# A change to a kernel

A Trainium2 kernel in raw Bass. Each change is traced through the code before it is run; then its result is given, and at the end why.

## The inputs

From the reference program:

~~~python
kernel_name = 'mk_decoder_preln_d4_seqx_r8_0bc415'
~~~

The reference program's inputs, by name, type and shape:

~~~text
x: float32 [8, 56, 128]
ctx_1024: float32 [8, 1500, 128]
mask_BxS2_ik0: int32 [8, 1500]
L0_attn_in_proj_w: float32 [384, 128]
L0_attn_in_proj_b: float32 [384]
L0_attn_out_w: float32 [128, 128]
L0_attn_out_b: float32 [128]
L0_attn_lin1_w: float32 [512, 128]
L0_attn_lin1_b: float32 [512]
L0_attn_lin2_w: float32 [128, 512]
L0_attn_lin2_b: float32 [128]
L0_attn_ln1_g: float32 [128]
L0_attn_ln1_b: float32 [128]
L0_attn_ln2_g: float32 [128]
L0_attn_ln2_b: float32 [128]
L0_xattn_Wq: float32 [128, 128]
L0_xattn_Wkv: float32 [256, 128]
L0_xattn_Wout: float32 [128, 128]
L0_ffn_ln_g: float32 [128]
L0_ffn_ln_b: float32 [128]
L0_ffn_Wq: float32 [128, 1024]
L0_ffn_Wk: float32 [128, 1024]
L0_ffn_Wv: float32 [128, 1024]
L0_ffn_q_scale: float32 [16, 1, 64]
L0_ffn_k_scale: float32 [16, 1, 64]
L0_ffn_Wo: float32 [1024, 128]
L0_ffn_gate_w: float32 [128, 8]
L0_ffn_gate_b: float32 [8]
L0_ffn_w1: float32 [8, 128, 512]
L0_ffn_b1: float32 [8, 512]
L0_ffn_w2: float32 [8, 512, 128]
L0_ffn_b2: float32 [8, 128]
L1_attn_norm1_w: float32 [128]
L1_attn_Wq: float32 [128, 128]
L1_attn_Wk: float32 [128, 128]
L1_attn_Wv: float32 [128, 128]
L1_attn_beta_w: float32 [128, 1]
L1_attn_beta_b: float32 [1]
L1_attn_Wo: float32 [128, 128]
L1_attn_alpha_logit: float32 [128]
L1_attn_norm2_w: float32 [128]
L1_attn_w_gate: float32 [128, 256]
L1_attn_w_up: float32 [128, 256]
L1_attn_w_down: float32 [256, 128]
L1_ffn_Wg: float32 [128, 8]
L1_ffn_W1: float32 [8, 128, 512]
L1_ffn_b1: float32 [8, 512]
L1_ffn_W2: float32 [8, 512, 128]
L1_ffn_b2: float32 [8, 128]
L2_attn_w_norm: float32 [128]
L2_attn_W_in: float32 [512, 128]
L2_attn_W_dt: float32 [256, 256]
L2_attn_b_dt: float32 [256]
L2_attn_W_out: float32 [128, 256]
L2_xattn_q_w: float32 [128, 128]
L2_xattn_q_b: float32 [128]
L2_xattn_k_w: float32 [128, 128]
L2_xattn_k_b: float32 [128]
L2_xattn_v_w: float32 [128, 128]
L2_xattn_v_b: float32 [128]
L2_ffn_weight: float32 [128, 128]
L3_attn_time_decay: float32 [64]
L3_attn_time_first: float32 [64]
L3_attn_W_key: float32 [64, 128]
L3_attn_W_value: float32 [64, 128]
L3_attn_W_output: float32 [128, 64]
L3_attn_W_shift: float32 [128, 128]
L3_attn_shift_gate: float32 [128]
L3_attn_ln_w: float32 [128]
L3_attn_ln_b: float32 [128]
L3_xattn_Wq: float32 [128, 128]
L3_xattn_bq: float32 [128]
L3_xattn_Wk: float32 [128, 128]
L3_xattn_bk: float32 [128]
L3_xattn_Wv: float32 [128, 128]
L3_xattn_bv: float32 [128]
L3_xattn_Wo: float32 [128, 128]
L3_xattn_bo: float32 [128]
L3_ffn_router: float32 [128, 8]
L3_ffn_experts_gate: float32 [8, 128, 64]
L3_ffn_experts_up: float32 [8, 128, 64]
L3_ffn_experts_down: float32 [8, 64, 128]
L3_ffn_shared_gate: float32 [128, 128]
L3_ffn_shared_up: float32 [128, 128]
L3_ffn_shared_down: float32 [128, 128]
~~~

## The kernel

This version passes the check below. Parts that the changes do not touch are left out, as marked.

~~~python
import concourse.bass as bass
from concourse import mybir
from contextlib import ExitStack
import math
import numpy as np
B, S, D = 8, 56, 128
T = B * S
SK = 1500
KP, KJ = 125, 12
E, F = 8, 512
FC = F // 128
TT, NT = 112, 4
# ... lines 13 to 52 left out
BIG0 = [("wq", 1024), ("wk", 1024), ("wv", 1024), ("wo", 1024), ("w1", E * F), ("w2", E * F)]
NBIG = sum(n for _, n in BIG0)
XL = [
    dict(name="l0x", hd=16, G=4, R=32, K1=128, K2=128, halves=1, rope=True, scale=0.25, valid=0),
    dict(name="l2x", hd=8, G=8, R=16, K1=65, K2=97, halves=2, rope=False, scale=1 / math.sqrt(8), valid=1),
    dict(name="l3x", hd=8, G=8, R=16, K1=65, K2=97, halves=2, rope=False, scale=8 ** -0.5, valid=2),
# ... lines 59 to 98 left out
def build(nc, small, big0, big1, ctx, mrow, mcol, rope, out, scratch):
# ... lines 100 to 104 left out
    with es:
# ... lines 106 to 108 left out
        def sem(name):
            if name not in made:
                made[name] = es.enter_context(nc.semaphore(name))
            return made[name]
# ... lines 113 to 121 left out
        def wb(name, a, n):
            return WB[:, BAT[name] + a:BAT[name] + a + n]
        X = w("x")
        IDN = w("ident")
        Y = sb("Y", [128, T])
        Z = sb("Z", [128, T])
# ... lines 128 to 130 left out
        KS = sb("KS", [128, 2, 12000 + 288], f16)
        KS32 = KS[:, :, :].rearrange("p a n -> p (a n)").bitcast(f32)
        R = sb("R", [128, 2 * KJ * D + 2 * SK + SK])
        CT = R[0:KP, 0:2 * KJ * D].rearrange("p (a j d) -> p a j d", a=2, j=KJ)
        KHL = R[:, 2 * KJ * D:2 * KJ * D + 2 * SK].bitcast(f16).rearrange(
            "p (a h n) -> p a h n", a=2, h=2)
        CTH = R[:, 2 * KJ * D + 2 * SK:].bitcast(f16).rearrange("p (h n) -> p h n", h=2)
# ... lines 138 to 155 left out
        PS = es.enter_context(nc.psum_tensor("PS", [128, 8, 512], f32))
# ... lines 157 to 160 left out
        def bank(n, cols=T, p=128):
            return PS[0:p, n, 0:cols]
# ... lines 163 to 176 left out
        V, A, G, PE = nc.vector, nc.scalar, nc.gpsimd, nc.tensor
        def mm(out_, l, r, start=True, stop=True, skip=False):
            return PE.matmul(out_, l, r, start=start, stop=stop, skip_group_check=skip)
# ... lines 180 to 194 left out
        def norm_act(act, name, src, eps, ready=None):
# ... lines 196 to 207 left out
            for h in range(2):
                act.wait_ge(sem("act_chain"), logs[h])
                A.activation(half(RS, h), half(RS, h), ACT.Exp, scale=-0.5).then_inc(sem("rstd_ready"), 1)
# ... lines 211 to 234 left out
        q0, k0, v0 = R[:, 0:T], R[:, T:2 * T], R[0:S, 2 * T:2 * T + 1024]
        QB = R[:, 1920:1920 + 1792].rearrange("p (a n) -> p a n", a=2)
        SM = R[:, 3712:3712 + 1792].rearrange("p (a n) -> p a n", a=2)
        VN = Z[0:S, 0:256].rearrange("p (a n) -> p a n", a=2)
        OG = R[0:S, 1920:1920 + 1024]
        H4 = R[:, 0:4 * T].rearrange("p (f t) -> p f t", f=FC)
        M16 = OM[0:S, 0, 0, 0:16]
        D16 = OM[0:S, 0, 0, 16:32]
        def l0a_pe(pe):
# ... lines 244 to 271 left out
            for b in range(B):
                last = PE.transpose(PS[:, 4, b * S:(b + 1) * S], OG[:, b * 128:(b + 1) * 128], IDN[0:S, 0:S])
            last.then_inc(sem("l0a_ot"), 1)
            pe.wait_ge(sem("l0a_a"), 1)
            mm(bank(5), w("l0a_out"), R[:, 4000:4000 + T]).then_inc(sem("l0a_o"), 1)
# ... lines 277 to 285 left out
        def l0a_act(act):
# ... lines 287 to 290 left out
            A.activation(v0.rearrange("p (a n) -> p a n", a=2), PS[0:S, 4:6, :], ACT.Copy).then_inc(sem("l0a_kv"), 1)
            for b in range(B):
                act.wait_ge(sem("l0a_less"), b + 1)
                A.activation(SM[0:S, b % 2, :], SM[0:S, b % 2, :], ACT.Exp).then_inc(sem("l0a_exp"), 1)
# ... lines 295 to 310 left out
        MROW = KS32[0:8, 0:SK].bitcast(i32)
        R16 = KS[0:8, 1, 0:2 * SK].rearrange("p (v k) -> p v k", v=2)
        KT32 = VA[:, 0, 0:2 * B * KJ].bitcast(i32)
        def masks_dve(dve):
            V.tensor_copy(IDH[:, :], IDN)
# ... lines 316 to 322 left out
        def l0a_dve(dve):
# ... lines 324 to 351 left out
            V.tensor_scalar(R[:, 4000:4000 + T], bank(4), 1 / math.sqrt(S), None, ALU.mult).then_inc(sem("l0a_a"), 1)
# ... lines 353 to 380 left out
        CTX = R[:, 0:2 * SK].bitcast(f16).rearrange("p (a h k) -> p a h k", a=2, h=2)
# ... lines 382 to 418 left out
        def x_sp(sp, L):
# ... lines 420 to 425 left out
            def stack_k(i, u, b, half):
# ... lines 427 to 429 left out
                for n in range(4):
                    sp.dma_start(ks(cfg, u)[cfg["R"] * n:cfg["R"] * (n + 1), g0:g0 + gs, :],
                                 kscr[u, :, n % 2, :].rearrange("(g p) n -> p g n", p=cfg["R"])[:, g0:g0 + gs, :]
# ... lines 433 to 436 left out
            def step(i, u, b, has_d, has_c, has_b):
# ... lines 438 to 450 left out
                if has_c:
# ... lines 452 to 454 left out
                    for h in range(2):
                        for n in range(4):
                            r0 = cfg["R"] * n + cfg["hd"] * h
# ... lines 458 to 493 left out
        def x_pe(pe, L, ahead=False):
# ... lines 495 to 506 left out
            def step(i, u, b, has_d, has_c, has_b):
# ... lines 508 to 516 left out
                def short(kind, c):
# ... lines 518 to 530 left out
                    elif kind == "T":
                        if c == 0:
                            pe.wait_ge(sem(f"ctx_in{u2}"), dma_at(L, i2, C_DMAS))
                        for k in range(4):
                            last = PE.transpose(PS[:, n, k * KP:(k + 1) * KP], CT[:, u2, 4 * c + k, :], IDN[0:KP, 0:KP])
                        last.then_inc(sem("t_ready"), 1)
                        before[n] = [(sem("t_copied"), THREE.at(L, b + 2, c + 1))]
                    elif kind in "KR":
# ... lines 539 to 548 left out
                        done = 2 * c + (kind == "R") + 1 if cfg["rope"] else c + 1
# ... lines 550 to 623 left out
        def x_act(act, L, ahead=False):
# ... lines 625 to 629 left out
            def step(i, u, b, has_d, has_c, has_b):
                i1, u1 = later(i, u, 1)
                i2, u2 = later(i, u, 2)
                for scores, maxima, other in slots(cfg):
                    if has_d:
                        for m in scores:
                            act.wait_ge(sem("s_ready"), UNITS.at(L, b, m + 1 + CLEAR))
                            act.wait_ge(sem("p_ready"), UNITS.at(L, b, m - 3 + 4))
                            A.activation(PH[:, m % 4, :, 0:S],
                                         PS[0:KP, score_bank(m), 0:T].rearrange("p (h t) -> p h t", h=8), ACT.Exp)
                            act.wait_ge(*low_done(L, b, m - 2))
                            A.activation(PR[m % 2][0:KP, :], PS[0:KP, score_bank(m), 0:T], ACT.Exp
                                         ).then_inc(sem("e_ready"), 1)
                    for kind, c in other:
                        if kind == "V" and has_c:
                            act.wait_ge(sem("v_ready"), THREE.at(L, b + 1, c + 1))
                            v, high, low = v_halves(cfg, banks[kind, c], u1, c)
                            A.activation(high, v, ACT.Copy).then_inc(sem("v_high"), 1)
                        if kind == "T" and has_b:
# ... lines 649 to 652 left out
                            A.activation(CTH[:, 0, c * 500:(c + 1) * 500], PS[:, banks[kind, c], 0:500], ACT.Copy
# ... lines 654 to 660 left out
                        if kind == "G" and has_b:
                            act.wait_ge(sem("g_ready"), ONE.at(L, b + 3))
                            A.activation(GC[:, one(b + 2), :], PS[:, one(banks[kind, c]), 0:128], ACT.Copy
                                         ).then_inc(sem("g_copied"), 1)
                        if kind == "SH" and has_c:
                            act.wait_ge(sem("sh_ready"), SHIFTS.at(L, b + 1, c + 1))
                            row = SR[96:97, u1, :] if cfg["rope"] else QS[96:97, u1, c * 512:(c + 1) * 512]
                            A.activation(row, PS[96:97, banks[kind, c], :], ACT.Copy).then_inc(sem("sh_copied"), 1)
# ... lines 669 to 673 left out
        def x_dve(dve, L, ahead=False):
# ... lines 675 to 694 left out
            def step(i, u, b, has_d, has_c, has_b):
                i1, u1 = later(i, u, 1)
                i2, u2 = later(i, u, 2)
                for scores, maxima, other in slots(cfg):
# ... lines 699 to 707 left out
                    for kind, c in other:
# ... lines 709 to 726 left out
                        if kind in "KR" and has_b:
                            src = PS[:, banks[kind, c], 0:500]
                            if cfg["rope"]:
                                r = int(kind == "R")
# ... lines 731 to 777 left out
        def x_pool(pool, L):
            cfg = XL[L]
            if L == 1:
                pool.wait_ge(*x_is(6))
                for u in range(2):
                    link(pool, "pool_chain", G.memset(KS32[64:128, u * 6144:u * 6144 + 4 * SK], 0.0))
                    link(pool, "pool_chain", G.memset(KS32[96:97, u * 6144:u * 6144 + 4 * SK], ONE_ONE))
# ... lines 785 to 812 left out
        def l0x_end_pe(pe):
            pe.wait_ge(sem("f_copied"), folds(0, B + 1))
            mm(bank(2), w("l0x_out"), AO[:, 1:, :]).then_inc(sem("x_out"), 1)
        def l0x_end_dve(dve):
            dve.wait_ge(sem("x_out"), 1)
            V.tensor_tensor(X, X, bank(2), ALU.add).then_inc(sem("x_ready"), 1)
        CF = sb("CF", [8, T])
        HR = KS32[:, 4096:4096 + 3 * T].rearrange("p (a t) -> p a t", a=3)
        TK = sb("TK", [TT, 12, NT, 8])
        TI = sb("TI", [TT, NT, 8], u32)
        TS = sb("TS", [TT, 8, NT])
        ROUTER_AT = {"l0f": 1, "l1f": 2, "l3f": 3}
        MOE_AT = {"l0f": 0, "l1f": 1}
        def moe_pe(pe, nm, hin):
            pe.wait_ge(sem("router_cf"), ROUTER_AT[nm])
            def coefficients(e):
                if e >= 2:
                    pe.wait_ge(sem("moe_hg"), (MOE_AT[nm] * E + e - 1) * FC)
                mm(bank(e % 2), bc(w("ident", e, 1, 8), 8, 128), CF[:, :]).then_inc(sem("moe_bc"), 1)
            def down(m):
                pe.wait_ge(sem("moe_hg"), MOE_AT[nm] * E * FC + m + 1)
                mm(bank(6), wb("w2", m * 128, 128), HR[:, m % 3, :], m == 0, False).then_inc(sem("moe_dn"), 1)
            for m in range(E * FC):
                if m % FC == 0:
                    coefficients(m // FC)
                if m >= 4:
                    pe.wait_ge(sem("moe_hid"), MOE_AT[nm] * E * FC + m - 3)
                mm(bank(2 + m % 4), wb("w1", m * 128, 128), hin).then_inc(sem("moe_up"), 1)
                if m >= 2:
                    down(m - 2)
            down(E * FC - 2)
            down(E * FC - 1)
            mm(bank(6), w(nm + "_b2", 0, 128, 8), CF[:, :], False, True).then_inc(sem("moe_sum"), 1)
        def moe_act(act, nm, func):
            for m in range(E * FC):
                act.wait_ge(sem("moe_up"), MOE_AT[nm] * E * FC + m + 1)
                if m >= 3:
                    act.wait_ge(sem("moe_dn"), MOE_AT[nm] * E * FC + m - 2)
                A.activation(HR[:, m % 3, :], bank(2 + m % 4), func, bias=w(nm + "_b1", m, 1)
                             ).then_inc(sem("moe_hid"), 1)
        def moe_dve(dve, nm):
            for m in range(E * FC):
                if m % FC == 0:
                    dve.wait_ge(sem("moe_bc"), MOE_AT[nm] * E + m // FC + 1)
                dve.wait_ge(sem("moe_hid"), MOE_AT[nm] * E * FC + m + 1)
                V.tensor_tensor(HR[:, m % 3, :], HR[:, m % 3, :], bank(m // FC % 2), ALU.mult
                                ).then_inc(sem("moe_hg"), 1)
        def router_pe(pe, nm, hin, weights, bias=None):
            for j in range(NT):
                dst = PS[0:TT, 7, j * 8:(j + 1) * 8]
                last = mm(dst, hin[:, j * TT:(j + 1) * TT], w(weights), True, bias is None)
                if bias is not None:
                    last = mm(dst, w("ones", 0, TT, 1), w(bias, 0, 8, 1), False, True)
            last.then_inc(sem("router_logits"), 1)
        def to_experts_pe(pe, nm, mats):
            pe.wait_ge(sem("router_route"), ROUTER_AT[nm])
            for k, n in enumerate(mats):
                for j in range(NT):
                    last = PE.transpose(PS[0:8, 2 + k, j * TT:(j + 1) * TT], TK[:, n, j, :], IDN[0:TT, 0:TT])
            last.then_inc(sem("router_byexp"), 1)
        def col(k):
            return bc(TS[:, k, :].unsqueeze(2), TT, NT, 8)
        def softmax_dve(dve, nm, top=False):
            dve.wait_ge(sem("router_logits"), ROUTER_AT[nm])
            link(dve, "dve_chain", V.tensor_copy(TK[:, 0], PS[0:TT, 7, 0:32].rearrange("p (j e) -> p j e", j=NT)))
            link(dve, "dve_chain", V.tensor_reduce(TS[:, 0, :], TK[:, 0], AX.X, ALU.max))
            V.tensor_tensor(TK[:, 1], TK[:, 0], col(0), ALU.subtract).then_inc(sem("router_gless"), 1)
            if top:
                for j in range(NT):
                    link(dve, "dve_chain", V.max(TK[:, 4, j, :], TK[:, 0, j, :]))
                    link(dve, "dve_chain", V.max_index(TI[:, j, :], TK[:, 4, j, :], TK[:, 0, j, :]))
                link(dve, "dve_chain", V.tensor_copy(TK[:, 5], TI[:, :, :]))
                for k in range(2):
                    link(dve, "dve_chain", V.tensor_tensor(
                        TK[:, 2 + k], bc(w("iota", p=TT).unsqueeze(1), TT, NT, 8),
                        bc(TK[:, 5, :, k:k + 1], TT, NT, 8), ALU.is_equal))
            dve.wait_ge(sem("router_gexp"), ROUTER_AT[nm])
            link(dve, "dve_chain", V.tensor_reduce(TS[:, 1, :], TK[:, 1], AX.X, ALU.add))
            link(dve, "dve_chain", V.reciprocal(TS[:, 1, :], TS[:, 1, :]))
        def softmax_act(act, nm):
# ... lines 893 to 905 stand in the diff
            normed(pe, "l0f_1")
            pe.wait_ge(sem("big0_in"), 96)
            def squares(m):
                pe.wait_ge(sem("l0f_sq"), m + 1)
                if m >= 2:
                    pe.wait_ge(sem("l0f_rs"), m - 1)
                mm(bank(4 + m % 2), w("half"), RQ[:, m % 4, :]).then_inc(sem("l0f_ss"), 1)
            for m in range(16):
                if m >= 4:
                    pe.wait_ge(sem("l0f_qk"), m - 3)
                mm(bank(RAW[m % 4]), wb("wq", m * 128, 128), Z[:, :]).then_inc(sem("l0f_raw"), 1)
                if m >= 2:
                    squares(m - 2)
            squares(14)
# ... lines 920 to 929 stand in the diff
                if b >= 2:
                    pe.wait_ge(sem("l0f_sb"), b - 1)
                for g in range(8):
                    for h in range(2):
                        last = mm(PS[64 * h:64 * h + 64, 2 + b % 2, g * S:(g + 1) * S],
                                  QK[64 * h:64 * h + 64, g, b, :], QK[64 * h:64 * h + 64, 8 + g, b, 0:S])
                last.then_inc(sem("l0f_s"), 1)
            values(0)
            scores(0)
            for b in range(B):
# ... lines 940 to 962 stand in the diff
                last = mm(bank(2), wb("wo", g * 128, 128), OA[:, g, :], g == 0, g == 7)
            last.then_inc(sem("l0f_proj"), 1)
            norm_pe(pe, "l0f_2", Z[:, :], (sem("l0f_z"), 1))
            normed(pe, "l0f_2")
            router_pe(pe, "l0f", Y[:, :], "l0f_gate", "row_gb")
            to_experts_pe(pe, "l0f", (2,))
            moe_pe(pe, "l0f", Y[:, :])
            norm_pe(pe, "l0f_3", Z[:, :], (sem("l0f_z"), 2))
        def l0f_act(act):
            norm_act(act, "l0f", X, 1e-5)
            norm_act(act, "l0f_1", None, 1e-5)
            def inverse(m):
                act.wait_ge(sem("l0f_ss"), m + 1)
                if m >= 4:
                    act.wait_ge(sem("l0f_qk"), m - 3)
                link(act, "act_chain", A.activation(RR[:, m % 4, :], bank(4 + m % 2), ACT.Ln, bias=1e-12))
                A.activation(RR[:, m % 4, :], RR[:, m % 4, :], ACT.Exp, scale=-0.5).then_inc(sem("l0f_rs"), 1)
            for m in range(16):
                act.wait_ge(sem("l0f_raw"), m + 1)
                if m >= 4:
                    act.wait_ge(sem("l0f_ss"), m - 3)
                A.activation(RQ[:, m % 4, :], bank(RAW[m % 4]), ACT.Square).then_inc(sem("l0f_sq"), 1)
                if m >= 2:
                    inverse(m - 2)
            inverse(14)
            inverse(15)
            for b in range(B):
# ... lines 990 to 1002 stand in the diff
            norm_act(act, "l0f_3", None, 1e-5)
        def l0f_pool(pool):
            pool.wait_ge(*x_is(2))
            G.memset(QK[:, 0:8, :, S:SP2], 0.0).then_inc(sem("l0f_clear"), 1)
        def l0f_dve(dve):
            norm_dve(dve, "l0f", X, Y[:, :])
            norm_dve(dve, "l0f_1", Y[:, :], Z[:, :], w("l0f_g"), w("l0f_c"))
            for m in range(16):
                dve.wait_ge(sem("l0f_rs"), m + 1)
                V.scalar_tensor_tensor(QK[:, m, :, 0:S], bank(RAW[m % 4]).rearrange("p (b t) -> p b t", b=B),
                                       w("l0f_qs" if m < 8 else "l0f_ks", m % 8, 1),
                                       RR[:, m % 4, :].rearrange("p (b t) -> p b t", b=B), ALU.mult, ALU.mult
                                       ).then_inc(sem("l0f_qk"), 1)
            m8, d8 = MM[:, 0, :], RD[:, 0, :]
            def less(b):
# ... lines 1018 to 1024 stand in the diff
                link(dve, "dve_chain", V.tensor_reduce(m8, s, AX.X, ALU.max))
# ... lines 1026 to 1037 stand in the diff
                if b + 1 < B:
                    less(b + 1)
                if b:
                    keep(b - 1)
            keep(B - 1)
            dve.wait_ge(sem("l0f_proj"), 1)
            V.tensor_copy(Z[:, :], bank(2)).then_inc(sem("l0f_z"), 1)
            norm_dve(dve, "l0f_2", Z[:, :], Y[:, :], w("l0f_g"), w("l0f_c"))
            softmax_dve(dve, "l0f")
            V.tensor_tensor(TK[:, 2], TK[:, 1], col(1), ALU.mult).then_inc(sem("router_route"), 1)
            dve.wait_ge(sem("router_byexp"), ROUTER_AT["l0f"])
            V.tensor_copy(CF[:, :], bank(2, T, 8)).then_inc(sem("router_cf"), 1)
            moe_dve(dve, "l0f")
            dve.wait_ge(sem("moe_sum"), 1)
            V.tensor_copy(Z[:, :], bank(6)).then_inc(sem("l0f_z"), 1)
            norm_dve(dve, "l0f_3", Z[:, :], Z[:, :], w("l0f_g"), w("l0f_c"))
            normed(dve, "l0f_3")
            V.tensor_tensor(X, X, Z[:, :], ALU.add).then_inc(sem("x_ready"), 1)
        def piece(n, cols=T, p=128):
            return KS32[0:p, n * 512:n * 512 + cols]
        lq, lkn, lkb, lbt, lnr, ld0, ld1, lve = (piece(n) for n in range(8))
        (mN1, mN1T, mE, mQA, mP2, mP2T, mY1, mY2, mP4, mDT, mM, mMT, mM2, mM2T, mM4T) = (
            piece(8 + n, T, TT) for n in range(15))
        RW = R[0:TT, 0:2560].rearrange("p (a n) -> p a n", a=5)
        AL = sb("AL", [128, 4])
        def tile(ap, j, n=TT):
            return ap[:, j * n:(j + 1) * n]
        def l1a_pe(pe):
            norm_pe(pe, "l1a", X, x_is(3))
            pe.wait_ge(sem("rest_in"), 16)
            norm_pe(pe, "l1a_1", None, None)
            normed(pe, "l1a_1")
            for n, name in enumerate(("l1a_k", "l1a_beta", "l1a_q", "l1a_v")):
                mm(bank(2 + n), w(name), Z[:, :]).then_inc(sem("l1a_proj"), 1)
            pe.wait_ge(sem("l1a_ksq"), 1)
            mm(bank(6), w("ones"), SQ[:, :]).then_inc(sem("l1a_kss"), 1)
            def products(k, *jobs):
                pe.wait_ge(sem("l1a_sb"), k)
                for n, l, r, cols in jobs:
                    for j in range(NT):
                        last = mm(PS[0:TT, n, j * cols:(j + 1) * cols], tile(l, j), tile(r, j, cols))
                last.then_inc(sem("l1a_done"), 1)
            products(1, (2, lkb, lkn, TT), (3, lkn, lkb, TT), (4, lkn, lq, TT))
            pe.wait_ge(sem("l1a_vb"), 1)
            for j in range(NT):
                last = PE.transpose(PS[0:TT, 5, j * 128:(j + 1) * 128], tile(lve, j), IDN)
            last.then_inc(sem("l1a_vt"), 1)
            products(2, (2, mN1T, mN1, TT), (3, mN1, mN1T, TT))
            products(3, (4, mP2, mY1, TT), (6, mP2T, mP2, TT))
            products(4, (2, mP4, mY2, TT))
            products(5, (3, mDT, mE, TT), (4, mE, mDT, TT), (6, mDT, RW[:, 0], 128))
            products(6, (2, mMT, mM, TT), (5, mM, mMT, TT))
            products(7, (3, mM2, mM2T, TT))
            products(8, (4, mM4T, RW[:, 1], 128))
            products(9, (6, mM2T, RW[:, 2], 128))
            products(10, (7, mMT, RW[:, 3], 128))
            pe.wait_ge(sem("l1a_sb"), 11)
            for j in range(NT):
                last = mm(PS[:, 2, j * TT:(j + 1) * TT], tile(RW[:, 4], j, 128), tile(mQA, j))
            last.then_inc(sem("l1a_done"), 1)
            pe.wait_ge(sem("l1a_sb"), 12)
            mm(bank(3), w("l1a_o"), lq).then_inc(sem("l1a_done"), 1)
            norm_pe(pe, "l1a_2", None, None)
            normed(pe, "l1a_2")
            for n in range(2):
                mm(bank(2 + n), w("l1a_gate", n * 128, 128), Y[:, :]).then_inc(sem("l1a_mlp"), 1)
                mm(bank(4 + n), w("l1a_up", n * 128, 128), Y[:, :]).then_inc(sem("l1a_mlp"), 1)
            for n in range(2):
                pe.wait_ge(sem("l1a_hid"), n + 1)
                last = mm(bank(6), w("l1a_down", n * 128, 128), piece(n), n == 0, n == 1)
            last.then_inc(sem("l1a_mlp"), 1)
        def l1a_act(act):
            norm_act(act, "l1a", X, 1e-5)
            norm_act(act, "l1a_1", Y[:, :], 1e-6, (sem("norm_ready"), NORM_AT["l1a"]))
            act.wait_ge(sem("l1a_proj"), 1)
            A.activation(SQ[:, :], bank(2), ACT.Square).then_inc(sem("l1a_ksq"), 1)
            act.wait_ge(sem("l1a_proj"), 2)
            A.activation(AL[:, 0:1], w("l1a_alpha"), ACT.Sigmoid).then_inc(sem("l1a_gates"), 1)
            A.activation(lbt, bank(3), ACT.Sigmoid, bias=w("l1a_bb")).then_inc(sem("l1a_gates"), 1)
            act.wait_ge(sem("l1a_kss"), 1)
# ... lines 1118 to 1185 left out
        LX = R[0:S, 0:1024]
        LX8 = LX.rearrange("p (b n) -> p b n", b=B)
        LXP = PS[0:S, 2:4, :].rearrange("p a (b n) -> p a b n", b=4)
        def l1x_pe(pe):
# ... lines 1190 to 1195 left out
            for b in range(B):
                last = PE.transpose(PS[:, 4, b * S:(b + 1) * S], LX[:, b * 128:(b + 1) * 128], IDN[0:S, 0:S])
            last.then_inc(sem("l1x_t"), 1)
        def l1x_act(act):
            norm_act(act, "l1x", X, 1e-5)
            act.wait_ge(sem("l1x_less"), 1)
            A.activation(LX, LX, ACT.Exp, scale=1 / math.sqrt(D)).then_inc(sem("l1x_e"), 1)
# ... lines 1203 to 1217 left out
        E8 = R[0:8, 0:6 * T].rearrange("p (a t) -> p a t", a=6)
# ... lines 1219 to 1255 left out
        def r(n, k=1):
            return R[:, n * T:(n + k) * T]
        SCAN = [SK + n * T for n in range(3)] + [2 * KJ * D + SK + n * T for n in range(6)]
        def scan(n):
            return R[:, SCAN[n]:SCAN[n] + T] if n < 9 else AO[:, 1:, :].rearrange("p b t -> p (b t)")
# ... lines 1261 to 1308 left out
        XQ = R[0:TT, 0:512]
        XQ4 = XQ.rearrange("p (j n) -> p j n", j=NT)
        def l2f_pe(pe):
# ... lines 1312 to 1317 left out
            PE.transpose(PS[:, 3, 0:128], R[:, 512:640], IDN).then_inc(sem("l2f_t"), 1)
            pe.wait_ge(sem("l2f_made"), 2)
            for j in range(NT):
                last = PE.transpose(PS[:, 4, j * TT:(j + 1) * TT], XQ[:, j * 128:(j + 1) * 128], IDN[0:TT, 0:TT])
            last.then_inc(sem("l2f_t"), 1)
            pe.wait_ge(sem("l2f_made"), 4)
            mm(bank(5), R[:, 768:896], R[:, 896:896 + T]).then_inc(sem("l2f_y"), 1)
        def l2f_act(act):
            norm_act(act, "l2f", X, 1e-5)
        def l2f_dve(dve):
            norm_dve(dve, "l2f", X, Y[:, :])
            c = AL
            wt, tq, t2 = w("l2f_w"), R[:, 512:640], R[:, 640:768]
# ... lines 1331 to 1347 left out
            V.tensor_copy(R[:, 768:896], PS[:, 3, 0:128]).then_inc(sem("l2f_made"), 1)
            dve.wait_ge(sem("l2f_t"), 2)
            V.tensor_copy(R[:, 896:896 + T], bank(4)).then_inc(sem("l2f_made"), 1)
# ... lines 1351 to 1355 left out
        def state(n):
            return R[0:ST, 2 * KJ * D + SK + n * T:2 * KJ * D + SK + (n + 1) * T]
# ... lines 1358 to 1369 left out
        def l3a_act(act):
            A.activation(GD[:, 0:1], w("l3a_gate"), ACT.Sigmoid).then_inc(sem("l3a_vecs"), 1)
            A.activation(GD[0:ST, 2:3], w("l3a_first", p=ST), ACT.Exp).then_inc(sem("l3a_vecs"), 1)
            A.activation(GD[0:ST, 3:4], w("l3a_decay", p=ST), ACT.Exp).then_inc(sem("l3a_vecs"), 1)
# ... lines 1374 to 1379 left out
            A.activation(state(0), state(0), ACT.Exp, scale=VEC[0:ST, 0:1]).then_inc(sem("l3a_sig"), 1)
# ... lines 1381 to 1660 left out
~~~

## The check

Each version is built for the chip and then run in the instruction-level simulator with its race detector on. The run must end, and the outputs must be finite and agree with the reference within bounds. A version can fail by a data race, a semaphore race, a deadlock, NaN or inf, wrong values, a read of memory that it has not written, or a refusal by the build. The simulator fills memory that was never written with NaN and refuses most reads of bytes that still belong to an earlier tile.

## Change 1, to the kernel above

~~~diff
--- before.py
+++ after.py
@@ -893,13 +893,14 @@
             act.wait_ge(sem("router_gless"), ROUTER_AT[nm])
             A.activation(TK[:, 1], TK[:, 1], ACT.Exp).then_inc(sem("router_gexp"), 1)
         QK = KS32[:, 0:8192].rearrange("p (m b t) -> p m b t", m=16, b=B)
-        VS = KS32[0:S, 8192:10240].rearrange("p (a n) -> p a n", a=2)
-        PT = KS32[0:S, 10240:12288].rearrange("p (a n) -> p a n", a=2)
+        VS = KS32[:, 8192:9216].rearrange("p (a n) -> p a n", a=2)
+        PT = KS32[:, 9216:10240].rearrange("p (a n) -> p a n", a=2)
         RR = R[:, 0:4 * T].rearrange("p (a n) -> p a n", a=4)
         RQ = R[:, 4 * T:8 * T].rearrange("p (a n) -> p a n", a=4)
         RAW = (2, 3, 6, 7)
-        SB2 = R[:, 0:2 * T].rearrange("p (a n) -> p a n", a=2)
-        OA = R[:, 2 * T:10 * T].rearrange("p (g t) -> p g t", g=8)
+        SB2 = R[:, 0:1024].rearrange("p (a g t) -> p a g t", a=2, g=8)
+        OA = R[:, 4 * T:12 * T].rearrange("p (g t) -> p g t", g=8)
+        OB = PS[:, 0:2, 0:4 * S].rearrange("p e (k t) -> p e k t", k=4)
         def l0f_pe(pe):
             norm_pe(pe, "l0f", X, x_is(2))
             norm_pe(pe, "l0f_1", Y[:, :], (sem("norm_ready"), NORM_AT["l0f"]))
@@ -920,10 +921,12 @@
             squares(15)
             pe.wait_ge(sem("l0f_qk"), 16)
             def values(b):
-                if b:
-                    pe.wait_ge(sem("l0f_vs"), b)
-                for n in range(2):
-                    last = mm(PS[0:S, 6 + n, :], Z[:, b * S:(b + 1) * S], wb("wv", n * 512, 512))
+                if b >= 2:
+                    pe.wait_ge(sem("l0f_vs"), b - 1)
+                by_parity = wb("wv", 0, 1024).rearrange("p (k e n) -> p e k n", k=4, e=2)
+                for e in range(2):
+                    last = mm(PS[64 * e:64 * e + S, 6 + b % 2, :].rearrange("p (k n) -> p k n", k=4),
+                              Z[:, b * S:(b + 1) * S], by_parity[:, e])
                 last.then_inc(sem("l0f_v"), 1)
             def scores(b):
                 pe.wait_ge(sem("l0f_clear"), 1)
@@ -940,23 +943,24 @@
                 if b + 1 < B:
                     scores(b + 1)
                 pe.wait_ge(sem("l0f_p"), b + 1)
-                if b:
-                    pe.wait_ge(sem("l0f_pt"), b)
-                for g in range(8):
-                    last = PE.transpose(PS[0:S, 4 + g // 4, g % 4 * 128:g % 4 * 128 + 128],
-                                        SB2[:, b % 2, g * S:(g + 1) * S], IDN)
+                if b >= 2:
+                    pe.wait_ge(sem("l0f_pt"), b - 1)
+                for k in range(4):
+                    last = PE.transpose(PS[:, 4 + b % 2, k * 128:(k + 1) * 128],
+                                        SB2[:, b % 2, 2 * k:2 * k + 2, :].rearrange("p g t -> p (g t)"), IDN)
                 last.then_inc(sem("l0f_t"), 1)
                 if b + 1 < B:
                     values(b + 1)
                 pe.wait_ge(sem("l0f_pt"), b + 1)
                 pe.wait_ge(sem("l0f_vs"), b + 1)
-                if b >= 2:
-                    pe.wait_ge(sem("l0f_oc"), b - 1)
+                if b:
+                    pe.wait_ge(sem("l0f_oc"), b)
                 for g in range(8):
+                    k, keys = g // 2, slice(64 * (g % 2), 64 * (g % 2) + S)
                     for h in range(2):
-                        last = mm(PS[64 * h:64 * h + 64, b % 2, g * S:(g + 1) * S],
-                                  VS[:, b % 2, (2 * g + h) * 64:(2 * g + h + 1) * 64],
-                                  PT[:, b % 2, g * 128 + 64 * h:g * 128 + 64 * h + S])
+                        last = mm(OB[64 * h:64 * h + 64, g % 2, k, :],
+                                  VS[keys, b % 2, (2 * k + h) * 64:(2 * k + h + 1) * 64],
+                                  PT[keys, b % 2, k * 128 + 64 * h:k * 128 + 64 * h + S])
                 last.then_inc(sem("l0f_o"), 1)
             pe.wait_ge(sem("l0f_oc"), B)
             for g in range(8):
@@ -990,13 +994,13 @@
                 act.wait_ge(sem("l0f_v"), b + 1)
                 if b >= 2:
                     act.wait_ge(sem("l0f_o"), b - 1)
-                A.activation(VS[:, b % 2, :].rearrange("p (a n) -> p a n", a=2), PS[0:S, 6:8, :], ACT.Copy
-                             ).then_inc(sem("l0f_vs"), 1)
+                A.activation(VS[0:S, b % 2, :], PS[0:S, 6 + b % 2, :], ACT.Copy)
+                A.activation(VS[64:64 + S, b % 2, :], PS[64:64 + S, 6 + b % 2, :], ACT.Copy).then_inc(sem("l0f_vs"), 1)
                 act.wait_ge(sem("l0f_sb"), b + 1)
-                A.activation(SB2[:, b % 2, :], SB2[:, b % 2, :], ACT.Exp).then_inc(sem("l0f_e"), 1)
+                s = SB2[:, b % 2, :, 0:S]
+                A.activation(s, s, ACT.Exp).then_inc(sem("l0f_e"), 1)
                 act.wait_ge(sem("l0f_t"), b + 1)
-                A.activation(PT[:, b % 2, :].rearrange("p (a n) -> p a n", a=2), PS[0:S, 4:6, :], ACT.Copy
-                             ).then_inc(sem("l0f_pt"), 1)
+                A.activation(PT[0:64 + S, b % 2, :], PS[0:64 + S, 4 + b % 2, :], ACT.Copy).then_inc(sem("l0f_pt"), 1)
             norm_act(act, "l0f_2", None, 1e-5)
             softmax_act(act, "l0f")
             moe_act(act, "l0f", ACT.Gelu_apprx_tanh)
@@ -1018,7 +1022,7 @@
                 dve.wait_ge(sem("l0f_s"), b + 1)
                 if b >= 2:
                     dve.wait_ge(sem("l0f_t"), b - 1)
-                s = SB2[:, b % 2, :].rearrange("p (g t) -> p g t", g=8)
+                s = SB2[:, b % 2, :, 0:S]
                 link(dve, "dve_chain", V.scalar_tensor_tensor(
                     s, bank(2 + b % 2).rearrange("p (g t) -> p g t", g=8), 10.0,
                     bc(w("causal").unsqueeze(1), 128, 8, S), ALU.mult, ALU.add))
@@ -1026,12 +1030,12 @@
                 V.tensor_tensor(s, s, bc(m8.unsqueeze(2), 128, 8, S), ALU.subtract).then_inc(sem("l0f_sb"), 1)
             def keep(b):
                 dve.wait_ge(sem("l0f_o"), b + 1)
-                V.tensor_copy(OA[:, :, b * S:(b + 1) * S], bank(b % 2).rearrange("p (g t) -> p g t", g=8)
+                V.tensor_copy(OA[:, :, b * S:(b + 1) * S].rearrange("p (k e) t -> p e k t", e=2), OB
                               ).then_inc(sem("l0f_oc"), 1)
             less(0)
             for b in range(B):
                 dve.wait_ge(sem("l0f_e"), b + 1)
-                s = SB2[:, b % 2, :].rearrange("p (g t) -> p g t", g=8)
+                s = SB2[:, b % 2, :, 0:S]
                 link(dve, "dve_chain", V.tensor_reduce(d8, s, AX.X, ALU.add))
                 link(dve, "dve_chain", V.reciprocal(d8, d8))
                 V.tensor_tensor(s, s, bc(d8.unsqueeze(2), 128, 8, S), ALU.mult).then_inc(sem("l0f_p"), 1)
~~~

### Trace

1. Hunks in order.
 - VS and PT: now 128 partitions, at KS32 columns 8192:9216 and 9216:10240, two slots of 512.
 - SB2: now R[:, 0:1024], pitch 64 per pair. OA moves to R[:, 1792:5376]. OB is new: PSUM banks 0 and 1, 224 columns each.
 - `values`: banks 6 + b%2, partitions 64e; wait on `l0f_vs` becomes `b - 1` for b >= 2.
 - Transposes: four of 128x128 into bank 4 + b%2; wait on `l0f_pt` becomes `b - 1`.
 - PV products: write OB, wait `l0f_oc >= b`.
 - ACT: two copies into VS, exp over 0:S, PT copy over partitions 0:120.
 - `less`, `keep` and the normalisation use the new views.

2. Space and bounds. R has 3072 + 3000 + 1500 = 7572 columns; OA ends at 12*448 = 5376. KS32 has 12288 columns and PT ends at 10240. QK is 16*8*64 = 8192 columns, so VS starts exactly after it. OB is 2*4*56 in banks of 512. No new allocation is made, so space cannot be refused.

3. SB2 against RR and RQ. RR is R[:, 0:1792], RQ is 1792:3584. SB2 overlays RR, OA overlays RQ. `less(0)` runs on DVE after `l0f_s >= 1`, which PE posts after `l0f_qk >= 16`; the sixteenth increment is DVE's last read of RR, itself behind `l0f_rs`, ACT's last RR write. RQ's last reader is PE's `squares(15)`, whose result ACT awaits by `l0f_ss` before `l0f_rs`. OA's first write is much later, behind `l0f_o`.

4. Are the pad columns 56..63 of each SB2 pair ever written? `s = SB2[:, b % 2, :, 0:S]` skips them, yet the transpose reads `2 * k:2 * k + 2, :` whole. Columns 0:1024 all lie inside RR, and RR slots 0 to 2 (0:1344) are written by `A.activation(RR[:, m % 4, :] ...)` on all 128 partitions and 448 columns. They hold exp(-0.5 ln(ss + 1e-12)), finite for a sum of squares. PE's read is ordered after those writes through `l0f_rs` and `l0f_qk`. So the pads are finite leftovers.

5. Where do pads go? Transposed column e*64 + t lands on partition e*64 + t. Partitions 56..63 and 120..127 are pad rows. ACT copies 0:120, all written by the transpose. PV takes `keys = slice(64 * (g % 2), 64 * (g % 2) + S)`, that is 0:56 or 64:120. Pads are never contracted. VS rows 56..63 are never read either.

6. Value layout. `"p (k e n) -> p e k n"` with 1024 columns gives n = 128; by_parity[:, e] is 4 blocks of 128, pair 2k+e. Output [56, 4, 128] fits one bank. VS row 64e+t, column k*128 + h*64 holds pair 2k+e, half h. The product reads `(2 * k + h) * 64` = 128k + 64h. For g = 5: k = 2, keys 64:120, VS columns 256+64h, which is pair 5. PT column `k * 128 + 64 * h` picks queries of half h. All match.

7. Output layout. OB[.., g%2, k] holds pair 2k+e. `keep` views OA's 8 pairs as (k e) and permutes to e k t, so OB[e, k] goes to OA pair 2k+e, which `OA[:, g, :]` reads against wo block g. Each side has a partition dim and three free dims.

8. Different row tiles in one PSUM bank? Pair parity fixes the row tile (start partition 0 or 64), and the bank is also g % 2. The Trainium skill's PSUM page says two TensorE writes from different row tiles of one tiling mode into one bank and quadrant at the same time collide; here even pairs use rows 0 and bank 0, odd pairs rows 64 and bank 1, and h only changes the column tile. In `values`, K = 128 for both e, and the outputs sit in quadrants 0-1 and 2-3, so neither `first_mm` clears the other's bits. Start partitions 0 and 64 with 56 or 64 rows fit tile positions.

9. Bank 6/7 reuse. values(0) to 6 and values(1) to 7 need no vs wait: RAW's last reads of 6 and 7 are behind `l0f_qk` 16. values(2) waits `l0f_vs >= 1`, ACT's copy of batch 0 from bank 6. values(7) waits 6, batch 5, bank 7. Exact.

10. The first of the two VS copies carries no increment. Does vs cover it? Both are on ScalarE, whose queue the skill calls strict FIFO, and PE needs the increment of the second. Moreover the product also waits `l0f_pt >= b + 1`, posted by an ACT instruction behind both copies, after an exp and further waits. For values(b+2) only vs stands behind the first copy's PSUM read; the two copies go in order on one queue, and `x_act` signals a PH and a PR write the same way with one `e_ready`. A small residue remains.

11. Banks 4/5. Squares' last reads of them are behind `l0f_qk` 16. Batch 2 waits `l0f_pt >= 1`, the copy of batch 0 out of bank 4; batch 7 waits 6, batch 5. PT and VS slots: ACT at b = 2 waits `l0f_o >= 1`, the products of batch 0, before writing either; at b = 7 it waits 6. SB2 slot: `less(2)` waits `l0f_t >= 1`.

12. OB is now single-buffered. Batch 1 waits `l0f_oc >= 1`, keep(0); batch 7 waits 7, keep(6). keep(b) waits `l0f_o >= b + 1`, so DVE never reads OB while PE writes it.

13. Deadlock from the tighter oc wait? PE trip b: scores(b+1), p, transposes, values(b+1), pt, vs, oc >= b. DVE trip b: e, p, less(b+1), keep(b-1). less(b+1) needs s = b+2 (PE posted it earlier in trip b) and t >= b (PE trip b-1). keep(b-1) needs o >= b, trip b-1. Thus trip 1: keep(0) runs on o = 1, then PE proceeds. ACT trip b needs v = b+1, from PE trip b-1. At b = 7 keep(6) comes in the loop and keep(7) after it, on o = 8; the final `l0f_oc` 8 then follows. No cycle.

14. Operand rules: ACT reads and writes at start partition 64 in PSUM and SBUF in fp32; transposes write fp32. The wb rhs has unit inner steps. Definitions of wb's storage dtype and bc are left out, unchanged in use.

15. Forecast: a pass. The riskiest new access is the transpose's read of SB2's unwritten pad columns, closed by the earlier `A.activation(RR[:, m % 4, :], RR[:, m % 4, :], ACT.Exp, scale=-0.5)` writes, with the single vs increment for two copies next.

Verdict before the run: it passes the check (chance of passing: 87 in 100).

### Result

The version passed the check.

## Why change 1 passed

A near version failed with a data race:

~~~text
PsumBankConflict: PSUM bank conflict (core 0): PE WRITE(PS) and the earlier DVE READ(PS) both use PSUM bank 0, partitions 0-31, and nothing orders them: the earlier instruction is DVE instruction #495 and engine PE is only synchronized with DVE instructions through #491.
Prior Instruction I-2240 : DVE TensorCopy wait:S[l0f_o]>=1 out=[dt.float32@R_set+1792:[[7572, 128], [448, 2], [896, 4], [1, 56]]] in=[dt.float32@PS_set:[[4096, 128], [512, 2], [1, 224]]]  update:S[l0f_oc]++1
[cut]
~~~

From that version to this one:

~~~diff
--- before.py
+++ after.py
@@ -901,5 +901,5 @@
         SB2 = R[:, 0:1024].rearrange("p (a g t) -> p a g t", a=2, g=8)
         OA = R[:, 4 * T:12 * T].rearrange("p (g t) -> p g t", g=8)
-        OB = PS[:, 0:2, 0:T].rearrange("p e (a k t) -> p e a k t", a=2, k=4)
+        OB = PS[:, 0:2, 0:4 * S].rearrange("p e (k t) -> p e k t", k=4)
         def l0f_pe(pe):
             norm_pe(pe, "l0f", X, x_is(2))
@@ -954,10 +954,10 @@
                 pe.wait_ge(sem("l0f_pt"), b + 1)
                 pe.wait_ge(sem("l0f_vs"), b + 1)
-                if b >= 2:
-                    pe.wait_ge(sem("l0f_oc"), b - 1)
+                if b:
+                    pe.wait_ge(sem("l0f_oc"), b)
                 for g in range(8):
                     k, keys = g // 2, slice(64 * (g % 2), 64 * (g % 2) + S)
                     for h in range(2):
-                        last = mm(OB[64 * h:64 * h + 64, g % 2, b % 2, k, :],
+                        last = mm(OB[64 * h:64 * h + 64, g % 2, k, :],
                                   VS[keys, b % 2, (2 * k + h) * 64:(2 * k + h + 1) * 64],
                                   PT[keys, b % 2, k * 128 + 64 * h:k * 128 + 64 * h + S])
@@ -1031,5 +1031,5 @@
             def keep(b):
                 dve.wait_ge(sem("l0f_o"), b + 1)
-                V.tensor_copy(OA[:, :, b * S:(b + 1) * S].rearrange("p (k e) t -> p e k t", e=2), OB[:, :, b % 2]
+                V.tensor_copy(OA[:, :, b * S:(b + 1) * S].rearrange("p (k e) t -> p e k t", e=2), OB
                               ).then_inc(sem("l0f_oc"), 1)
             less(0)
~~~

The most breakable place is the reuse of `OB`. The kernel before the change wrote batch b to `bank(b % 2)`, so `l0f_oc >= b - 1` from `b >= 2` was enough: the next batch used the other bank. The change instead gives banks 0 and 1 to the two pair parities, and every batch writes both. Batch b may then write only after `keep(b - 1)` has read, which `if b:` with `pe.wait_ge(sem("l0f_oc"), b)` enforces: batch 1 waits for 1, batch 7 for 7.

The near version kept the old wait and separated batches by columns, `OB[..., g % 2, b % 2, k, :]`. At b = 1 it had no `l0f_oc` wait. The message shows a DVE TensorCopy waiting `S[l0f_o]>=1`, which is `keep(0)`, with input step 512 over 2 banks and 224 columns. The unordered PE write in bank 0, partitions 0-31, is likely that of batch 1. Disjoint columns do not help. The deciding rule, stated by the PSUM page of the Trainium skill and by the message, goes by bank and 32-partition quadrant.

Within a batch, parity picks both row tile and bank (`64 * (g % 2)` and `g % 2`), so in the `OB` products two row tiles never write one bank. The simulator's pass settles nothing about the chip.

The trace in hindsight. The forecast was right. Step 12 decided it: "Batch 1 waits `l0f_oc >= 1`, keep(0); batch 7 waits 7, keep(6)", with step 8 covering row tiles and step 13 the tighter wait's order. One clause of step 10 is false: `l0f_vs` is not all that stands behind the first copy for `values(b + 2)`, because PE has already waited `l0f_pt >= b + 1` in trip b, and ACT posts that after both copies. Step 15 ranked the `SB2` pad columns as riskiest, while the near version broke at the `OB` reuse that step 12 had closed. For the simulator, the result settles the doubt in step 10 about one `l0f_vs` increment for two copies, and the finite pads of step 4. Step 14 left `wb`'s dtype and `bc` open, since their definitions are not fully printed; the build accepted them.

To carry over. When a change moves double-buffering of a PSUM result from separate banks to shared ones, recount the writer's wait on the reader's semaphore per bank and quadrant: the next batch's first write must wait for the previous batch's read, even at disjoint columns.
